# A change to a kernel

A Trainium2 kernel in raw Bass. Each change is traced through the code before it is run; then its result is given, and at the end why.

## The inputs

From the reference program:

~~~python
kernel_name = 'mk_macaron_d1_jaxref_r4_713f3a'
~~~

The reference program's inputs, by name, type and shape:

~~~text
L0_attn_x: float32 [8, 512, 256]
L0_attn_Wqkv: float32 [4, 768, 256]
L0_attn_bqkv: float32 [4, 768]
L0_attn_Wo: float32 [4, 256, 256]
L0_attn_bo: float32 [4, 256]
L0_ffn_Wc: float32 [256, 32, 4]
L0_ffn_bc: float32 [32, 4]
L0_ffn_W1: float32 [32, 4, 256, 32]
L0_ffn_b1: float32 [32, 4, 32]
L0_ffn_W2: float32 [32, 4, 256, 32]
L0_ffn_b2: float32 [32, 4, 256]
~~~

## The kernel

This version passes the check below. Parts that the changes do not touch are left out, as marked.

~~~python
from contextlib import ExitStack
import numpy as np
import concourse.bass as bass
from concourse import mybir
from concourse.alu_op_type import AluOpType as ALU
ACT = mybir.ActivationFunctionType
AX = mybir.AxisListType
F32 = mybir.dt.float32
BF16 = mybir.dt.bfloat16
P = 128
BANK = 512
D = 256
C = D // P
TOK = 4096
NT = TOK // P
GT = 32
NG = TOK // GT
G = P // GT
NX = 128
F = 32
J = P // F
NQ = NX // J
PARTS = 3
IT = 4
NI = NT // IT
SL = 4
GI = 2
EPS = 1e-5
BATCH = 8
DIL = 4
H = 16
HD = D // H
HC = P // HD
HB = 4
NB = H // HB
BRANCH_WEIGHT = 1.0 / DIL
HALF = 4
QK = 2
PAIRS = 6
def done(n):
    return n + 3
def slot_done(k, unit=1):
    return (k + 2) * unit
def prime(eng, *sems, by=2):
    for s in sems:
        eng.sem_inc(s, by)
def pipelined(eng, n, *stages, turn=2):
    most = max(lag for _, lag in stages)
    ahead = -(-most // turn) * turn
    def step(m, i, static=True):
        for f, lag in stages:
            if static and not 0 <= turn * m + i - lag < n:
                continue
            f(m + (i - lag) // turn, (i - lag) % turn)
    for v in range(ahead):
        step(v // turn, v % turn)
    with eng.Fori(0, (n - ahead) // turn) as k:
        for i in range(turn):
            step(k + ahead // turn, i, static=False)
    for v in range(n, n + most):
        step(v // turn, v % turn)
def ffn_stage(nc, tag, src, dst, wts, s_seen):
    parts_d = nc.dram_tensor(f"parts_{tag}", (NI, PARTS, GT, G, IT * D), BF16).ap()
# ... lines 64 to 68 left out
    with ExitStack() as ctx:
        def sb(name, shape, dt=F32):
            return ctx.enter_context(nc.sbuf_tensor(f"{name}_{tag}", shape, dt))
        def sem(name):
            return nc.alloc_semaphore(f"{name}_{tag}")
        def sems(name, n=2):
            return [sem(f"{name}{s}_") for s in range(n)]
        PT = sb("PT", [P, C, NX, NG])
        flat = PT[:, :, :, :].rearrange("p c x n -> p (c x n)")
        used = [0]
        def carve(names, *shape, dt=F32):
            n = int(np.prod(shape)) * (2 if dt == BF16 else 4) // 4
            v = flat[:, used[0]:used[0] + n]
            used[0] += n
            v = v.bitcast(dt) if dt != F32 else v
            return v.rearrange(f"p ({names}) -> p {names}", **dict(zip(names.split(), shape)))
        xin = carve("s t d", 4, IT, D)
        xn = carve("s t d", 2, IT, D)
        rest = carve("s t d", 2, IT, D)
        part = carve("n k t d", NI, PARTS, IT, D, dt=BF16)
        xT = carve("s c m", 2, C, IT * P)
        lg = carve("s g t", 2, IT * G, GT)
        choice3T = carve("s g k t", 2, IT * G, PARTS, GT, dt=BF16)
        choiceT = sb("choiceT", [P, TOK], BF16)
        choice = sb("choice", [PARTS * GT, NG, NX], BF16)
        wc = sb("wc", [P, C, NX])
        bc = sb("bc", [P, 1])
        tie = sb("tie", [P, GT])
        b1 = sb("b1", [P, NQ])
        b2 = sb("b2", [P, C, NX])
        idf = sb("idf", [P, P])
        idb = sb("idb", [P, P], BF16)
        jmask = sb("jmask", [P, J])
        st6 = sb("st6", [P, 2, IT, 6])
        mv = sb("mv", [P, 2, IT, 2])
        eps = sb("eps", [P, 1])
        std = sb("std", [P, 2, IT])
        rstd = sb("rstd", [P, 2, IT])
        mx = sb("mx", [P, 2, IT * G])
        w1 = sb("w1", [P, 2, C, P])
        w2 = sb("w2", [P, 2, D])
        hid = sb("hid", [P, 2, NG])
        QUAD = (C + 1) * J * NG
        shared = sb("shared", [P, 2 * (QUAD + G * D)])
        stack = shared[0:PARTS * GT, 0:SL * GI * G * D // 2].bitcast(BF16).rearrange(
            "p (s g d) -> p s g d", s=SL, d=D)
        quads = shared[:, 0:2 * QUAD].rearrange("p (s m) -> p s m", s=2)
        quad = quads[:, :, 0:C * J * NG].rearrange("p s (c j n) -> p s c j n", c=C, j=J)
        hbd = quads[:, :, C * J * NG:].rearrange("p s (j n) -> p s j n", j=J)
        grp = quads[:, :, 0:C * J * NG].rearrange("p s (g c x) -> p s g c x", g=G, c=C)
        back = shared[:, 2 * QUAD:].rearrange("p (s g d) -> p s g d", s=2, g=G)
        chf = sb("chf", [P, 2, P])
        xr = sb("xr", [P, 2, 2, D])
        xo = sb("xo", [P, 2, 2, D])
        PS = ctx.enter_context(nc.psum_tensor(f"PS_{tag}", [P, 8, BANK], F32))
        def two_banks(s):
            return PS[:, 2 * s:2 * s + 2, :]
        s_const, s_set = sem("const"), sem("set")
        s_x, s_stat, s_aggr, s_std, s_rstd, s_xn = (
            sems("x"), sem("stat"), sem("aggr"), sem("std"), sem("rstd"), sem("xn"))
        s_hi, s_rest, s_mid, s_lo, s_parts = sem("hi"), sem("rest"), sem("mid"), sem("lo"), sems("parts")
        s_tp, s_xT, s_lgp, s_lg, s_mx, s_choiceT = (
            sem("tp"), sem("xT"), sem("lgp"), sem("lg"), sem("mx"), sem("choiceT"))
        s_choice3T, s_turn, s_choice = sem("choice3T"), sem("turn"), sem("choice")
        s_stack, s_gat, s_gathered = sems("stack", SL), sem("gat"), sems("gathered", SL)
        s_quad, s_w1, s_w2, s_h, s_hid, s_hbd, s_y, s_ye = (
            sem("quad"), sems("w1"), sems("w2"), sem("h"), sem("hid"), sem("hbd"), sem("y"), sem("ye"))
        s_grp, s_bp, s_back, s_chf, s_sum, s_xr, s_xo, s_out = (
            sems("grp"), sem("bp"), sem("back"), sem("chf"), sem("sum"), sems("xr"), sem("xo"), sems("out"))
        consts = [(idf, wts["idf"]), (wc, wts["wc"]), (bc, wts["bc"]), (tie, wts["tie"])]
        late_consts = [(b1, wts["b1"]), (b2, wts["b2"]), (jmask, wts["jmask"])]
        CONST = 16 * len(consts)
        ALL_CONST = CONST + 16 * len(late_consts)
        def choice_turned(t):
            return t + 1 + 2 * IT
        def gathered(t):
            return t + 1 + SL
        block = ctx.enter_context(nc.Block())
        @block.sync
        def _(sp):
            prime(sp, *s_w1, *s_w2, *s_xr, *s_out, *s_parts, *s_stack, by=16)
            prime(sp, *s_x, by=16 * G)
            def load_x(k, s):
                sp.wait_ge(s_stat, done(2 * k + s - 2))
                for g in range(G):
                    sp.dma_start(xin[g::G, 2 * (k % 2) + s], src_items[2 * k + s, g]).then_inc(s_x[s], 16)
            def store_parts(k, s):
                sp.wait_ge(s_lo, done(2 * k + s))
                sp.sem_inc(s_seen, 1)
                sp.wait_ge(s_parts[s], slot_done(k - 1, 16))
                sp.dma_start(parts_items[2 * k + s], part[:, 2 * k + s].rearrange("p k t d -> p k (t d)")
                             ).then_inc(s_parts[s], 16)
# ... lines 161 to 175 left out
            def load_stack(k, i):
                n, part_of = 2 * k + i // 2, i % 2 * GI * G * D
                sp.dma_start(stack[:, i].rearrange("p g d -> p (g d)"),
                             parts_rows[n, :, part_of:part_of + GI * G * D]).then_inc(s_stack[i], 16)
            for s in range(2):
                store_parts(NI // 2 - 1, s)
            for i in range(SL):
                load_stack(0, i)
            for s in range(2):
                sp.wait_ge(s_parts[s], slot_done(NI // 2 - 1, 16))
            with sp.Fori(1, NT // GI // SL) as k:
                for i in range(SL):
                    sp.wait_ge(s_gat, gathered(GI * (SL * (k - 1) + i + 1) - 1))
                    load_stack(k, i)
            def load_w1(k, s):
                sp.wait_ge(s_h, done(2 * k + s - 2))
                sp.dma_start(w1[:, s], wts["w1"][2 * k + s]).then_inc(s_w1[s], 16)
            def load_w2(k, s):
                sp.wait_ge(s_y, done(2 * k + s - 2))
                sp.dma_start(w2[:, s], wts["w2"][2 * k + s]).then_inc(s_w2[s], 16)
            pipelined(sp, NQ, (load_w1, 0), (load_w2, 2))
            def load_xr(k, s):
                sp.dma_start(xr[:, s], src_pairs[2 * k + s]).then_inc(s_xr[s], 16)
            def store_xo(k, s):
                sp.wait_ge(s_xo, done(2 * (2 * k + s) + 1))
                sp.dma_start(dst_pairs[2 * k + s], xo[:, s]).then_inc(s_out[s], 16)
            for s in range(2):
                load_xr(0, s)
# ... lines 204 to 208 left out
                store_xo(NT // 4 - 1, s)
            for s in range(2):
                sp.wait_ge(s_out[s], slot_done(NT // 4 - 1, 16))
        @block.gpsimd
        def _(pool):
            prime(pool, s_rest, s_lo, s_grp[1])
            pool.memset(eps[:], EPS).then_inc(s_set, 1)
            pool.wait_ge(s_const, CONST)
            pool.tensor_copy(idb[:], idf[:]).then_inc(s_set, 1)
            def less_high(k, s):
                pool.wait_ge(s_hi, done(2 * k + s))
                pool.wait_ge(s_mid, done(2 * k + s - 2))
                pool.wait_ge(s_lo, done(2 * k + s - 2))
                pool.sem_inc(s_seen, 1)
                pool.tensor_tensor(rest[:, s], xn[:, s], part[:, 2 * k + s, 0], ALU.subtract
                                   ).then_inc(s_rest, 1)
            def low(k, s):
                pool.wait_ge(s_mid, done(2 * k + s))
                pool.wait_ge(s_rest, done(2 * k + s))
                pool.sem_inc(s_seen, 1)
                pool.tensor_tensor(part[:, 2 * k + s, 2], rest[:, s], part[:, 2 * k + s, 1],
                                   ALU.subtract).then_inc(s_lo, 1)
            pipelined(pool, NI, (less_high, 0), (low, 1))
            pool.wait_ge(s_ye, done(NQ - 1))
            with pool.Fori(0, NT // 2) as k:
                for s in range(2):
                    t = 2 * k + s
                    pool.wait_ge(s_bp, done(t - 2))
                    pool.sem_inc(s_seen, 1)
                    pool.tensor_tensor(
                        grp[:, s, :, 1, :].rearrange("p g x -> p x g"), PT[:, 1, :, bass.ds(t * G, G)],
                        b2[:, 1, :, None].broadcast_to([P, NX, G]), ALU.add).then_inc(s_grp[1], 1)
        @block.scalar
        def _(act):
            prime(act, s_std, s_hi, s_mid, s_xT, s_choice, s_hid, s_ye, s_back, s_chf)
            prime(act, *s_gathered[0::2], by=1)
            act.wait_ge(s_set, 1)
            def deviations(k, s):
                act.wait_ge(s_aggr, done(2 * k + s))
                act.wait_ge(s_rstd, done(2 * k + s - 2))
                act.activation(std[:, s], mv[:, s, :, 1], ACT.Sqrt, bias=eps[:, 0:1]
                               ).then_inc(s_std, 1)
            def high(k, s):
                act.wait_ge(s_xn, done(2 * k + s))
                act.activation(part[:, 2 * k + s, 0], xn[:, s], ACT.Copy).then_inc(s_hi, 1)
            def columns(k, s):
                act.wait_ge(s_tp, done(2 * k + s))
                act.wait_ge(s_lgp, done(2 * k + s - 2))
                act.activation(xT[:, s], two_banks(s), ACT.Copy).then_inc(s_xT, 1)
            def middle(k, s):
                act.wait_ge(s_rest, done(2 * k + s))
                act.activation(part[:, 2 * k + s, 1], rest[:, s], ACT.Copy).then_inc(s_mid, 1)
            def spread(h):
                def f(k, s):
                    t = IT * (2 * k + s) + h
                    act.wait_ge(s_turn, choice_turned(t))
                    act.activation(choice[:, bass.ds(t * G, G), :],
                                   PS[0:PARTS * GT, 6 + h % 2, :].rearrange("p (g x) -> p g x", g=G),
                                   ACT.Copy).then_inc(s_choice, 1)
                return f
            pipelined(act, NI, (deviations, 0), (high, 1), (columns, 1), (spread(0), 4), (spread(1), 4),
                      (middle, 2), (spread(2), 4), (spread(3), 4))
            with act.Fori(0, NT // SL) as k:
                for i in range(0, SL, 2):
                    act.wait_ge(s_gat, gathered(SL * k + i))
                    act.activation(PT[:, :, :, bass.ds((SL * k + i) * G, G)],
                                   two_banks(i).rearrange("p c (g x) -> p c x g", g=G),
                                   ACT.Copy).then_inc(s_gathered[i], 1)
            act.wait_ge(s_const, ALL_CONST)
            def hidden(k, s):
                act.wait_ge(s_h, done(2 * k + s))
                act.wait_ge(s_hbd, done(2 * k + s - 2))
                act.activation(hid[:, s], PS[:, 4 + s, 0:NG], ACT.Relu,
                               bias=b1[:, bass.ds(2 * k + s, 1)]).then_inc(s_hid, 1)
            def keep(k, s):
                q = 2 * k + s
                act.wait_ge(s_y, done(q))
                act.activation(PT[:, :, bass.ds(q * J, J), :],
                               two_banks(s).rearrange("p c (j n) -> p c j n", j=J),
                               ACT.Copy).then_inc(s_ye, 1)
            pipelined(act, NQ, (hidden, 0), (keep, 2))
            act.wait_ge(s_choiceT, done(NI - 1))
            with act.Fori(0, NT // 2) as k:
                for s in range(2):
                    t = 2 * k + s
                    act.wait_ge(s_sum, done(t - 2))
                    act.activation(chf[:, s], choiceT[:, bass.ds(t * P, P)], ACT.Copy).then_inc(s_chf, 1)
                    act.wait_ge(s_bp, done(t))
                    act.activation(back[:, s], two_banks(s).rearrange("p b (g d) -> p (b g) d", d=D),
                                   ACT.Copy).then_inc(s_back, 1)
        @block.vector
        def _(dve):
            prime(dve, s_choice3T, s_stat, s_aggr, s_rstd, s_xn, s_lg, s_mx, s_choiceT, s_quad,
                  s_hbd, s_grp[0], s_xo)
            prime(dve, *s_gathered[1::2], by=1)
            def stats(k, s):
                n = 2 * k + s
                dve.wait_ge(s_x[s], slot_done(k, 16 * G))
                for t in range(IT):
                    ins = dve.bn_stats(st6[:, s, t], xin[:, 2 * (k % 2) + s, t])
                ins.then_inc(s_stat, 1)
                dve.wait_ge(s_stat, done(n))
                dve.sem_inc(s_seen, 1)
                for t in range(IT):
                    ins = dve.bn_aggr(mv[:, s, t], st6[:, s, t])
                ins.then_inc(s_aggr, 1)
            def norm(k, s):
                n = 2 * k + s
                dve.wait_ge(s_std, done(n))
                dve.reciprocal(rstd[:, s], std[:, s]).then_inc(s_rstd, 1)
                dve.wait_ge(s_rstd, done(n))
                dve.wait_ge(s_tp, done(n - 2))
                dve.wait_ge(s_rest, done(n - 2))
                for t in range(IT):
                    ins = dve.tensor_scalar(xn[:, s, t], xin[:, 2 * (k % 2) + s, t], mv[:, s, t, 0:1],
                                            rstd[:, s, t:t + 1], ALU.subtract, ALU.mult)
                ins.then_inc(s_xn, 1)
            def choose(k, s):
# ... lines 327 to 331 left out
                ).then_inc(s_lg, 1)
                dve.wait_ge(s_lg, done(n))
                dve.tensor_reduce(mx[:, s], lg[:, s], AX.X, ALU.max).then_inc(s_mx, 1)
                dve.wait_ge(s_mx, done(n))
                dve.tensor_tensor(
                    choiceT[:, bass.ds(n * IT * P, IT * P)].rearrange("p (g t) -> p g t", t=GT),
                    lg[:, s], mx[:, s, :, None].broadcast_to([P, IT * G, GT]), ALU.is_equal
                ).then_inc(s_choiceT, 1)
                dve.wait_ge(s_choiceT, done(n))
                dve.wait_ge(s_turn, choice_turned(IT * (n - 1) - 1))
                dve.sem_inc(s_seen, 1)
                dve.tensor_copy(
                    choice3T[:, s],
                    choiceT[:, bass.ds(n * IT * P, IT * P)].rearrange("p (g t) -> p g t", t=GT)[:, :, None, :]
                    .broadcast_to([P, IT * G, PARTS, GT])).then_inc(s_choice3T, 1)
            pipelined(dve, NI, (stats, 0), (norm, 1), (choose, 3))
            with dve.Fori(0, NT // SL) as k:
                for i in range(1, SL, 2):
                    dve.wait_ge(s_gat, gathered(SL * k + i))
                    dve.tensor_copy(PT[:, :, :, bass.ds((SL * k + i) * G, G)],
                                    two_banks(i).rearrange("p c (g x) -> p c x g", g=G)
                                    ).then_inc(s_gathered[i], 1)
            def take(k, s):
                q = 2 * k + s
                dve.wait_ge(s_h, done(q - 2))
                dve.tensor_copy(quad[:, s].rearrange("p c j n -> p c (j n)"),
                                PT[:, :, bass.ds(q * J, J), :].rearrange("p c j n -> p c (j n)")
                                ).then_inc(s_quad, 1)
            def spread_hidden(k, s):
                dve.wait_ge(s_hid, done(2 * k + s))
                dve.wait_ge(s_y, done(2 * k + s - 2))
                dve.tensor_tensor(hbd[:, s], hid[:, s, None, :].broadcast_to([P, J, NG]),
                                  jmask[:, :, None].broadcast_to([P, J, NG]), ALU.mult
                                  ).then_inc(s_hbd, 1)
            for i in range(SL):
                dve.wait_ge(s_gathered[i], slot_done(NT // SL - 1))
            dve.wait_ge(s_const, ALL_CONST)
            pipelined(dve, NQ, (take, 0), (spread_hidden, 1))
            def group(k, i):
                t, s = SL * k + i, i % 2
                dve.wait_ge(s_bp, done(t - 2))
                dve.tensor_tensor(
                    grp[:, s, :, 0, :].rearrange("p g x -> p x g"), PT[:, 0, :, bass.ds(t * G, G)],
                    b2[:, 0, :, None].broadcast_to([P, NX, G]), ALU.add).then_inc(s_grp[0], 1)
            def result(k, i):
                dve.wait_ge(s_sum, done(SL * k + i))
                s, half = divmod(i, 2)
                dve.wait_ge(s_xr[s], slot_done(k, 16))
                dve.wait_ge(s_out[s], slot_done(k - 1, 16))
                dve.scalar_tensor_tensor(xo[:, s, half], PS[:, 6 + half, 0:D], 0.5, xr[:, s, half],
                                         ALU.mult, ALU.add).then_inc(s_xo, 1)
            dve.wait_ge(s_ye, done(NQ - 1))
            pipelined(dve, NT, (group, 0), (result, 2), turn=SL)
        @block.tensor
        def _(pe):
            prime(pe, s_turn, by=2 * IT)
            prime(pe, s_tp, s_lgp, s_h, s_y, s_bp, s_sum)
            prime(pe, s_gat, by=SL)
            pe.wait_ge(s_const, CONST)
            pe.wait_ge(s_set, 2)
            def transposes(k, s):
                pe.wait_ge(s_xn, done(2 * k + s))
                pe.wait_ge(s_xT, done(2 * k + s - 2))
                for c in range(C):
                    in_order = PS[:, 2 * s + c, :].rearrange("p (g j t) -> p j t g", g=G, j=IT)
                    for j in range(IT):
                        ins = pe.transpose(in_order[:, j], xn[:, s, j, c * P:(c + 1) * P], idf[:])
                ins.then_inc(s_tp, 1)
            def logits(k, s):
                pe.wait_ge(s_xT, done(2 * k + s))
                pe.wait_ge(s_lg, done(2 * k + s - 2))
                for c in range(C):
                    ins = pe.matmul(PS[:, 4 + s, :], wc[:, c], xT[:, s, c], start=c == 0, stop=c == C - 1)
                ins.then_inc(s_lgp, 1)
            def turns(h):
                def f(k, s):
                    t = IT * (2 * k + s) + h
                    pe.wait_ge(s_choice3T, done(2 * k + s))
                    pe.wait_ge(s_choice, done(t - 2))
                    for g in range(G):
                        ins = pe.matmul(PS[0:PARTS * GT, 6 + h % 2, g * NX:(g + 1) * NX],
                                        choice3T[:, s, h * G + g].rearrange("p k t -> p (k t)"),
                                        idb[:], start=True, stop=True)
                    ins.then_inc(s_turn, 1)
                return f
            pipelined(pe, NI, (transposes, 0), (turns(0), 3), (turns(1), 3), (logits, 1),
                      (turns(2), 3), (turns(3), 3))
            pe.wait_ge(s_choice, done(NT - 1))
            for s in range(2):
                pe.wait_ge(s_parts[s], slot_done(NI // 2 - 1, 16))
            with pe.Fori(0, NT // (GI * SL)) as k8:
                for i8 in range(GI * SL):
                    t, m, i = GI * SL * k8 + i8, i8 // GI, i8 % SL
                    if i8 % GI == 0:
                        pe.wait_ge(s_stack[m], slot_done(k8, 16))
                    pe.wait_ge(s_gathered[i], slot_done(GI * k8 + i8 // SL - 1))
                    for c in range(C):
                        for g in range(G):
                            ins = pe.matmul(PS[:, 2 * i + c, g * NX:(g + 1) * NX],
                                            stack[:, m, i8 % GI * G + g, c * P:(c + 1) * P],
                                            choice[:, t * G + g, :], start=True, stop=True)
                    ins.then_inc(s_gat, 1)
            def first_product(k, s):
                pe.wait_ge(s_quad, done(2 * k + s))
                pe.wait_ge(s_w1[s], slot_done(k, 16))
                pe.wait_ge(s_hid, done(2 * k + s - 2))
                for c in range(C):
                    for j in range(J):
                        ins = pe.matmul(PS[j * F:(j + 1) * F, 4 + s, 0:NG],
                                        w1[:, s, c, j * F:(j + 1) * F], quad[:, s, c, j],
                                        start=c == 0, stop=c == C - 1)
                ins.then_inc(s_h, 1)
            def second_product(k, s):
                pe.wait_ge(s_hbd, done(2 * k + s))
                pe.wait_ge(s_w2[s], slot_done(k, 16))
                pe.wait_ge(s_ye, done(2 * k + s - 2))
                for c in range(C):
                    ins = pe.matmul(PS[:, 2 * s + c, :], w2[:, s, c * P:(c + 1) * P],
                                    hbd[:, s].rearrange("p j n -> p (j n)"), start=True, stop=True)
                ins.then_inc(s_y, 1)
            pipelined(pe, NQ, (first_product, 0), (second_product, 2))
            def by_expert(k, s):
                for c in range(C):
                    pe.wait_ge(s_grp[c], done(2 * k + s))
                pe.wait_ge(s_back, done(2 * k + s - 2))
                for g in range(G):
                    for c in range(C):
                        at = (g % 2) * D + c * P
                        ins = pe.transpose(PS[:, 2 * s + g // 2, at:at + P], grp[:, s, g, c], idf[:])
                ins.then_inc(s_bp, 1)
            def to_tokens(k, s):
                pe.wait_ge(s_back, done(2 * k + s))
                pe.wait_ge(s_chf, done(2 * k + s))
                pe.wait_ge(s_xo, done(2 * k + s - 2))
                for g in range(G):
                    ins = pe.matmul(PS[g * GT:(g + 1) * GT, 6 + s, 0:D], chf[:, s, g * GT:(g + 1) * GT],
                                    back[:, s, g], start=True, stop=True)
                ins.then_inc(s_sum, 1)
            pipelined(pe, NT, (by_expert, 0), (to_tokens, 1))
def attention_stage(nc, src, dst, wts, s_seen):
    qk_d = nc.dram_tensor("qk_parts", (QK, DIL, C, 2, PARTS, P, BANK), BF16).ap()
# ... lines 473 to 477 left out
    with ExitStack() as ctx:
        def sb(name, shape, dt=F32):
            return ctx.enter_context(nc.sbuf_tensor(f"{name}_at", shape, dt))
        def sem(name):
            return nc.alloc_semaphore(f"{name}_at")
        def sems(name, n=2):
            return [sem(f"{name}{s}_") for s in range(n)]
        xnT = sb("xnT", [P, C, DIL, BATCH, P])
        stack = sb("stack", [PAIRS * HD, 2, QK, C, HC, BANK], BF16)
        tiles = "p c i b m -> p c (i b) m"
        xin = sb("xin", [P, 4, DIL, D])
        split = xin[:].rearrange("p s i d -> p (s i d)").bitcast(BF16)[:, 0:4 * PARTS * BANK].rearrange(
            "p (u r m) -> p u r m", u=4, r=PARTS)
# ... lines 491 to 506 left out
        low = sb("low", [P, 2, H])
# ... lines 508 to 514 left out
        xr = sb("xr", [P, 2, D])
        xrb = sb("xrb", [P, 2, D])
        xo = sb("xo", [P, 2, D])
        PS = ctx.enter_context(nc.psum_tensor("PS_at", [P, 8, BANK], F32))
        TURN, OUTB, MISC = NB, NB + 2, NB + 3
        s_const, s_set, s_x = sem("const"), sem("set"), sems("x")
        s_stat, s_aggr, s_std, s_rstd, s_xn, s_tp, s_xT = (
            sem("stat"), sem("aggr"), sem("std"), sem("rstd"), sem("xn"), sem("tp"), sem("xT"))
        s_wqk, s_p, s_hi, s_rest, s_mid, s_lo, s_split = (
            sems("wqk"), sem("p"), sem("hi"), sem("rest"), sem("mid"), sem("lo"), sems("split", 4))
# ... lines 525 to 530 left out
        s_proj, s_xr, s_xrb, s_xo, s_out = sem("proj"), sems("xr"), sem("xrb"), sem("xo"), sems("out")
        consts = [(idf, wts["idf"]), (wv, wts["wv"]), (wo, wts["wo"]),
                  (bqk, wts["bqk"]), (bv, wts["bv"]), (bo, wts["bo"])]
        CONST = 16 * len(consts)
        def bank_done(u):
            return u + 1 + 2 * NB
        def unit_done(u):
            return u + 1 + 4
# ... lines 539 to 543 left out
            def load_x(k, s):
                sp.wait_ge(s_stat, done(2 * k + s - 2))
                sp.dma_start(xin[:, 2 * (k % 2) + s], by_batch[2 * k + s]).then_inc(s_x[s], 16)
# ... lines 547 to 555 left out
            def store_split(k):
                for i in range(4):
                    f, a = divmod(i, 2)
                    sp.wait_ge(s_lo, done(4 * k + i))
                    sp.dma_start(qk_units[a, k, f], split[:, i]).then_inc(s_split[i], 16)
            def load_group(a, c, i, f):
                at = 0
                for n in range(PARTS, 0, -1):
                    first = (PARTS - n) * a
                    sp.dma_start(
                        stack[at * HD:(at + n) * HD, f, a, c].rearrange("p h m -> p (h m)"),
                        qk_rows[a, c, i, f, first * HD:(first + n) * HD, :]).then_inc(s_load[f], 16)
                    at += n
            def announce(k, f):
                sp.wait_ge(s_load[f], slot_done(k, 16 * QK * C * PARTS))
                sp.sem_inc(s_stacked, 1)
# ... lines 572 to 592 left out
            def load_xr(t, s, branch, b):
                sp.wait_ge(s_xrb, done(t - 2))
                sp.dma_start(xr[:, s], src_tiles[branch, b]).then_inc(s_xr[s], 16)
            def store_xo(t, s, branch, b):
                sp.wait_ge(s_xo, done(t))
                sp.dma_start(dst_tiles[branch, b], xo[:, s]).then_inc(s_out[s], 16)
            def rows(k, i):
                if not (isinstance(k, int) and k == 0 and i < 3):
                    j = i - 3
                    store_xo(8 * k + j, j % 2, k + j // 8, j % 8)
                if not (isinstance(k, int) and 8 * k + i >= NT):
                    load_xr(8 * k + i, i % 2, k + i // 8, i % 8)
# ... lines 605 to 620 left out
        def _(pool):
            prime(pool, s_lo, s_xs, s_xrb)
            pool.memset(eps[:], EPS).then_inc(s_set, 1)
            pool.memset(v[:], 0.0).then_inc(s_set, 1)
            pool.wait_ge(s_const, CONST)
            pool.tensor_scalar(bqk[:, 0], bqk[:, 0], -float(HD) ** -0.5, None, ALU.mult).then_inc(s_set, 1)
            pool.tensor_scalar(bo[:], bo[:], BRANCH_WEIGHT, None, ALU.mult).then_inc(s_set, 1)
            pool.wait_ge(s_set, 4)
            def low_part(k, i):
                pool.wait_ge(s_mid, done(4 * k + i))
                pool.tensor_tensor(split[:, i, (PARTS - 1) * (1 - i % 2)], y[:, i], split[:, i, 1],
                                   ALU.subtract).then_inc(s_lo, 1)
            pipelined(pool, 8 * DIL, (low_part, 0), turn=4)
            x_tiles = xnT[:].rearrange(tiles)
            def tile_columns(k, s):
                pool.wait_ge(s_vp, done(2 * k + s - 2))
                pool.sem_inc(s_seen, 1)
                pool.tensor_copy(xs[:, s], x_tiles[:, :, 2 * k + s, :]).then_inc(s_xs, 1)
            def residual(k, s):
                pool.wait_ge(s_xr[s], slot_done(k, 16))
                pool.wait_ge(s_xo, done(2 * k + s - 2))
                pool.sem_inc(s_seen, 1)
                pool.tensor_tensor(xrb[:, s], xr[:, s], bo[:, k // 4], ALU.add).then_inc(s_xrb, 1)
            pipelined(pool, NT, (tile_columns, 0), (residual, 2))
        @block.scalar
        def _(act):
            prime(act, s_std, s_xT)
            prime(act, s_hi, by=4)
            prime(act, s_exp, by=2 * NB)
            prime(act, s_pT[1], by=1)
            act.wait_ge(s_set, 2)
            def deviations(k, s):
                act.wait_ge(s_aggr, done(2 * k + s))
                act.wait_ge(s_rstd, done(2 * k + s - 2))
                act.activation(std[:, s], mv[:, s, :, 1], ACT.Sqrt, bias=eps[:, 0:1]
                               ).then_inc(s_std, 1)
            def columns(k, s):
                act.wait_ge(s_tp, done(2 * k + s))
                act.activation(xnT[:, :, :, 2 * k + s, :],
                               PS[:, 2 * s:2 * s + 2, :].rearrange("p c (i m) -> p c i m", i=DIL),
                               ACT.Copy).then_inc(s_xT, 1)
            pipelined(act, BATCH, (deviations, 0), (columns, 2))
            act.wait_ge(s_const, CONST)
            act.wait_ge(s_set, 4)
            def values(k, i):
                a = i % 2
                act.wait_ge(s_p, done(4 * k + i))
                act.wait_ge(s_split[i], slot_done(k - 1, 16))
                act.sem_inc(s_seen, 1)
                for result in (y[:, i], split[:, i, (PARTS - 1) * a]):
                    ins = act.activation(result, PS[:, 4 + i, :], ACT.Identity, bias=bqk[:, a, bass.ds(k, 1)],
                                         scale=1.0 if a else -float(HD) ** -0.5)
                ins.then_inc(s_hi, 1)
            pipelined(act, 8 * DIL, (values, 0), turn=4)
            def exps(j):
                def f(k, s):
                    u = NB * (2 * k + s) + j
                    act.wait_ge(s_low, bank_done(u))
                    act.wait_ge(s_turn, bank_done(u - 2 * NB))
                    act.wait_ge(s_scale, done(2 * k + s - 2))
                    for g in range(HB):
                        h = HB * j + g
                        ins = act.activation(prob[:, s, j, g], PS[:, j, g * P:(g + 1) * P], ACT.Exp,
                                             bias=low[:, s, h:h + 1], scale=-1.0,
                                             accum_out=total[:, s, h:h + 1])
                    ins.then_inc(s_exp, 1)
                return f
            def turned(j):
                def f(k, s):
                    act.wait_ge(s_turn, bank_done(NB * (2 * k + s) + j))
                    act.activation(probT[:, j].rearrange("p g q -> p (g q)"), PS[:, TURN + 1, :],
                                   ACT.Copy).then_inc(s_pT[1], 1)
                return f
            pipelined(act, NT, (exps(0), 0), (turned(1), 1), (exps(1), 0),
                      (exps(2), 0), (turned(3), 1), (exps(3), 0))
# ... lines 696 to 700 left out
            def stats(k, s):
                n = 2 * k + s
                dve.wait_ge(s_x[s], slot_done(k, 16))
                for t in range(DIL):
                    ins = dve.bn_stats(st6[:, s, t], xin[:, 2 * (k % 2) + s, t])
                ins.then_inc(s_stat, 1)
                dve.wait_ge(s_stat, done(n))
                dve.sem_inc(s_seen, 1)
                for t in range(DIL):
                    ins = dve.bn_aggr(mv[:, s, t], st6[:, s, t])
                ins.then_inc(s_aggr, 1)
            def norm(k, s):
                n = 2 * k + s
                dve.wait_ge(s_std, done(n))
                dve.reciprocal(rstd[:, s], std[:, s]).then_inc(s_rstd, 1)
                dve.wait_ge(s_rstd, done(n))
                dve.wait_ge(s_tp, done(n - 2))
                for t in range(DIL):
                    ins = dve.tensor_scalar(xn[:, s, t], xin[:, 2 * (k % 2) + s, t], mv[:, s, t, 0:1],
                                            rstd[:, s, t:t + 1], ALU.subtract, ALU.mult)
                ins.then_inc(s_xn, 1)
            pipelined(dve, BATCH, (stats, 0), (norm, 1))
            def rest(k, i):
                dve.wait_ge(s_hi, unit_done(4 * k + i))
                dve.tensor_tensor(y[:, i], y[:, i], split[:, i, (PARTS - 1) * (i % 2)], ALU.subtract
                                  ).then_inc(s_rest, 1)
            def middle(k, i):
                dve.wait_ge(s_rest, done(4 * k + i))
                dve.tensor_copy(split[:, i, 1], y[:, i]).then_inc(s_mid, 1)
            pipelined(dve, 8 * DIL, (rest, 0), (middle, 0), turn=4)
            def lows(j):
                def f(k, s):
                    u = NB * (2 * k + s) + j
                    dve.wait_ge(s_s, bank_done(u))
                    dve.wait_ge(s_exp, bank_done(u - 2 * NB))
                    dve.tensor_reduce(low[:, s, HB * j:HB * (j + 1)],
                                      PS[:, j, :].rearrange("p (g k) -> p g k", g=HB), AX.X, ALU.min
                                      ).then_inc(s_low, 1)
                return f
            def turned(j):
                def f(k, s):
                    dve.wait_ge(s_turn, bank_done(NB * (2 * k + s) + j))
                    dve.tensor_copy(probT[:, j].rearrange("p g q -> p (g q)"), PS[:, TURN, :]
                                    ).then_inc(s_pT[0], 1)
                return f
            def scales(k, s):
                n = 2 * k + s
                dve.wait_ge(s_exp, bank_done(NB * n + NB - 1))
                dve.wait_ge(s_wide, done(n - 2))
                dve.reciprocal(scale[:, s], total[:, s]).then_inc(s_scale, 1)
                dve.wait_ge(s_scale, done(n))
                dve.wait_ge(s_wideT, done(n - 2))
                dve.tensor_copy(scale_wide[:, s].rearrange("p (h d) -> p h d", h=H),
                                scale[:, s, :, None].broadcast_to([P, H, HD])).then_inc(s_wide, 1)
            def values(k, s):
                dve.wait_ge(s_vp, done(2 * k + s))
                dve.wait_ge(s_pv, done(2 * k + s - 2))
                for o in range(2):
                    odd = "p (h o d) -> p h o d"
                    ins = dve.tensor_tensor(
                        v[:, s].rearrange("p (h o) d -> p h o d", o=2)[:, :, o, o * HD:(o + 1) * HD],
                        PS[:, MISC, 0:D].rearrange(odd, o=2, d=HD)[:, :, o],
                        bv[:, k // 4].rearrange(odd, o=2, d=HD)[:, :, o], ALU.add)
                ins.then_inc(s_v, 1)
            def scaled(k, s):
                n = 2 * k + s
                dve.wait_ge(s_wideT, done(n))
                dve.wait_ge(s_oT, done(n - 1))
                dve.tensor_copy(scaleT[:], PS[:, OUTB, D:2 * D]).then_inc(s_scaleT, 1)
                dve.wait_ge(s_scaleT, done(n))
                dve.wait_ge(s_proj, done(n - 2))
                dve.tensor_tensor(oT[:, s], PS[:, OUTB, 0:D], scaleT[:], ALU.mult).then_inc(s_oT, 1)
            def result(k, s):
                dve.wait_ge(s_proj, done(2 * k + s))
                dve.wait_ge(s_xrb, done(2 * k + s))
                dve.wait_ge(s_out[s], slot_done(k - 1, 16))
                dve.scalar_tensor_tensor(xo[:, s], PS[:, MISC, D:2 * D], BRANCH_WEIGHT, xrb[:, s],
                                         ALU.mult, ALU.add).then_inc(s_xo, 1)
# ... lines 779 to 828 left out
            def turns(j):
                def f(k, s):
                    t = 2 * k + s
                    pe.wait_ge(s_exp, bank_done(NB * t + j))
                    pe.wait_ge(s_pT[j % 2], slot_done(2 * t + j // 2 - 1))
                    for g in range(HB):
                        ins = pe.transpose(PS[:, TURN + j % 2, g * P:(g + 1) * P], prob[:, s, j, g], idf[:])
                    ins.then_inc(s_turn, 1)
                return f
            def values(k, s):
                pe.wait_ge(s_xs, done(2 * k + s))
                pe.wait_ge(s_xo, done(2 * k + s - 2))
                for e in range(C):
                    ins = pe.matmul(PS[:, MISC, 0:D], xs[:, s, e], wv[:, k // 4, e], start=e == 0,
                                    stop=e == C - 1)
                ins.then_inc(s_vp, 1)
# ... lines 845 to 857 left out
            def scale_rows(k, s):
                pe.wait_ge(s_wide, done(2 * k + s))
                for c in range(C):
                    ins = pe.transpose(PS[:, OUTB, D + c * P:D + (c + 1) * P],
                                       scale_wide[:, s, c * P:(c + 1) * P], idf[:])
                ins.then_inc(s_wideT, 1)
            def project(k, s):
                pe.wait_ge(s_oT, done(2 * k + s))
                t = 2 * k + s
                pe.wait_ge(s_v, done(min(t + 1, NT - 1) if isinstance(k, int) else t + 1))
                for c in range(C):
                    ins = pe.matmul(PS[:, MISC, D:2 * D], oT[:, s, c * P:(c + 1) * P], wo[:, k // 4, c],
                                    start=c == 0, stop=c == C - 1)
                ins.then_inc(s_proj, 1)
# ... lines 872 to 874 left out
def macaron(nc, x, out, wts):
    x1 = nc.dram_tensor("x1", (TOK, D), F32).ap()
    x2 = nc.dram_tensor("x2", (TOK, D), F32).ap()
    with nc.semaphore("seen") as s_seen:
        with nc.cleanup_on_exit():
            ffn_stage(nc, "a", x, x1, wts, s_seen)
        with nc.cleanup_on_exit():
            attention_stage(nc, x1, x2, wts, s_seen)
        ffn_stage(nc, "b", x2, out, wts, s_seen)
_INS = ["x", "wc", "bc", "tie", "w1", "b1", "w2", "b2", "idf", "jmask", "wqk", "bqk", "wv", "bv",
        "wo", "bo"]
def kernel(L0_attn_x, L0_attn_Wqkv, L0_attn_bqkv, L0_attn_Wo, L0_attn_bo,
# ... lines 887 to 915 left out
    aps = {k: nc.dram_tensor(f"in_{k}", arrays[f"in_{k}"].shape, F32, kind="ExternalInput").ap()
           for k in _INS}
    out = nc.dram_tensor("out", (TOK, D), F32, kind="ExternalOutput").ap()
# ... lines 919 to 922 left out
~~~

## The check

Each version is built for the chip and then run in the instruction-level simulator with its race detector on. The run must end, and the outputs must be finite and agree with the reference within bounds. A version can fail by a data race, a semaphore race, a deadlock, NaN or inf, wrong values, a read of memory that it has not written, or a refusal by the build. The simulator fills memory that was never written with NaN and refuses most reads of bytes that still belong to an earlier tile.

## Change 1, to the kernel above

~~~diff
--- before.py
+++ after.py
@@ -7,6 +7,7 @@
 AX = mybir.AxisListType
 F32 = mybir.dt.float32
 BF16 = mybir.dt.bfloat16
+F32R = mybir.dt.float32r
 P = 128
 BANK = 512
 D = 256
@@ -90,7 +91,8 @@
         lg = carve("s g t", 2, IT * G, GT)
         choice3T = carve("s g k t", 2, IT * G, PARTS, GT, dt=BF16)
         choiceT = sb("choiceT", [P, TOK], BF16)
-        choice = sb("choice", [PARTS * GT, NG, NX], BF16)
+        choice_mem = sb("choice", [P, NG, NX], BF16)
+        choice = choice_mem[0:PARTS * GT]
         wc = sb("wc", [P, C, NX])
         bc = sb("bc", [P, 1])
         tie = sb("tie", [P, GT])
@@ -107,19 +109,25 @@
         mx = sb("mx", [P, 2, IT * G])
         w1 = sb("w1", [P, 2, C, P])
         w2 = sb("w2", [P, 2, D])
-        hid = sb("hid", [P, 2, NG])
-        QUAD = (C + 1) * J * NG
-        shared = sb("shared", [P, 2 * (QUAD + G * D)])
-        stack = shared[0:PARTS * GT, 0:SL * GI * G * D // 2].bitcast(BF16).rearrange(
-            "p (s g d) -> p s g d", s=SL, d=D)
-        quads = shared[:, 0:2 * QUAD].rearrange("p (s m) -> p s m", s=2)
-        quad = quads[:, :, 0:C * J * NG].rearrange("p s (c j n) -> p s c j n", c=C, j=J)
-        hbd = quads[:, :, C * J * NG:].rearrange("p s (j n) -> p s j n", j=J)
-        grp = quads[:, :, 0:C * J * NG].rearrange("p s (g c x) -> p s g c x", g=G, c=C)
-        back = shared[:, 2 * QUAD:].rearrange("p (s g d) -> p s g d", s=2, g=G)
+        stack = sb("stack", [PARTS * GT, SL, GI * G, D], BF16)
+        hbd, hbd_lo = sb("hbd", [P, 2, J, NG], F32R), sb("hbd_lo", [P, 2, J, NG], F32R)
+        w2_hi, w2_lo = sb("w2_hi", [P, 4, D], F32R), sb("w2_lo", [P, 4, D], F32R)
+        choice_f32 = choice_mem[:].rearrange("p g x -> p (g x)").bitcast(F32)
+        used[0] = 0
+        def late(names, *shape):
+            n = int(np.prod(shape))
+            v = choice_f32[:, used[0]:used[0] + n]
+            used[0] += n
+            return v.rearrange(f"p ({names}) -> p {names}", **dict(zip(names.split(), shape)))
+        quad = late("s c j n", 2, C, J, NG)
+        hid = late("s n", 4, NG)
+        hid_hi = late("s n", 4, NG)
+        grp = late("s g c x", 2, G, C, NX)
+        back = late("s g d", 2, G, D)
+        xr = late("s t d", 2, 2, D)
+        xo = quad.rearrange("p s c j n -> p (s c j n)")[:, 0:4 * D].rearrange(
+            "p (s t d) -> p s t d", s=2, t=2)
         chf = sb("chf", [P, 2, P])
-        xr = sb("xr", [P, 2, 2, D])
-        xo = sb("xo", [P, 2, 2, D])
         PS = ctx.enter_context(nc.psum_tensor(f"PS_{tag}", [P, 8, BANK], F32))
         def two_banks(s):
             return PS[:, 2 * s:2 * s + 2, :]
@@ -133,12 +141,15 @@
         s_stack, s_gat, s_gathered = sems("stack", SL), sem("gat"), sems("gathered", SL)
         s_quad, s_w1, s_w2, s_h, s_hid, s_hbd, s_y, s_ye = (
             sem("quad"), sems("w1"), sems("w2"), sem("h"), sem("hid"), sem("hbd"), sem("y"), sem("ye"))
+        s_hid_lo, s_hbd_lo, s_w2_hi, s_w2_lo = sem("hid_lo"), sem("hbd_lo"), sem("w2_hi"), sem("w2_lo")
         s_grp, s_bp, s_back, s_chf, s_sum, s_xr, s_xo, s_out = (
             sems("grp"), sem("bp"), sem("back"), sem("chf"), sem("sum"), sems("xr"), sem("xo"), sems("out"))
         consts = [(idf, wts["idf"]), (wc, wts["wc"]), (bc, wts["bc"]), (tie, wts["tie"])]
         late_consts = [(b1, wts["b1"]), (b2, wts["b2"]), (jmask, wts["jmask"])]
         CONST = 16 * len(consts)
         ALL_CONST = CONST + 16 * len(late_consts)
+        def quad_done(q):
+            return q + 1 + 4
         def choice_turned(t):
             return t + 1 + 2 * IT
         def gathered(t):
@@ -188,12 +199,12 @@
                     sp.wait_ge(s_gat, gathered(GI * (SL * (k - 1) + i + 1) - 1))
                     load_stack(k, i)
             def load_w1(k, s):
-                sp.wait_ge(s_h, done(2 * k + s - 2))
+                sp.wait_ge(s_h, quad_done(2 * k + s - 2))
                 sp.dma_start(w1[:, s], wts["w1"][2 * k + s]).then_inc(s_w1[s], 16)
             def load_w2(k, s):
-                sp.wait_ge(s_y, done(2 * k + s - 2))
+                sp.wait_ge(s_w2_lo, quad_done(2 * k + s - 2))
                 sp.dma_start(w2[:, s], wts["w2"][2 * k + s]).then_inc(s_w2[s], 16)
-            pipelined(sp, NQ, (load_w1, 0), (load_w2, 2))
+            pipelined(sp, NQ, (load_w1, 0), (load_w2, 0))
             def load_xr(k, s):
                 sp.dma_start(xr[:, s], src_pairs[2 * k + s]).then_inc(s_xr[s], 16)
             def store_xo(k, s):
@@ -212,6 +223,7 @@
         @block.gpsimd
         def _(pool):
             prime(pool, s_rest, s_lo, s_grp[1])
+            prime(pool, s_hbd_lo, by=4)
             pool.memset(eps[:], EPS).then_inc(s_set, 1)
             pool.wait_ge(s_const, CONST)
             pool.tensor_copy(idb[:], idf[:]).then_inc(s_set, 1)
@@ -229,7 +241,16 @@
                 pool.tensor_tensor(part[:, 2 * k + s, 2], rest[:, s], part[:, 2 * k + s, 1],
                                    ALU.subtract).then_inc(s_lo, 1)
             pipelined(pool, NI, (less_high, 0), (low, 1))
-            pool.wait_ge(s_ye, done(NQ - 1))
+            pool.wait_ge(s_const, ALL_CONST)
+            def spread_low(k, i):
+                pool.wait_ge(s_hid_lo, quad_done(4 * k + i))
+                pool.wait_ge(s_y, quad_done(4 * k + i - 2))
+                pool.sem_inc(s_seen, 1)
+                pool.tensor_tensor(hbd_lo[:, i % 2], hid[:, i, None, :].broadcast_to([P, J, NG]),
+                                   jmask[:, :, None].broadcast_to([P, J, NG]), ALU.mult
+                                   ).then_inc(s_hbd_lo, 1)
+            pipelined(pool, NQ, (spread_low, 0), turn=4)
+            pool.wait_ge(s_ye, quad_done(NQ - 1))
             with pool.Fori(0, NT // 2) as k:
                 for s in range(2):
                     t = 2 * k + s
@@ -240,7 +261,8 @@
                         b2[:, 1, :, None].broadcast_to([P, NX, G]), ALU.add).then_inc(s_grp[1], 1)
         @block.scalar
         def _(act):
-            prime(act, s_std, s_hi, s_mid, s_xT, s_choice, s_hid, s_ye, s_back, s_chf)
+            prime(act, s_std, s_hi, s_mid, s_xT, s_choice, s_back, s_chf)
+            prime(act, s_hid, s_w2_hi, s_ye, by=4)
             prime(act, *s_gathered[0::2], by=1)
             act.wait_ge(s_set, 1)
             def deviations(k, s):
@@ -275,18 +297,28 @@
                                    two_banks(i).rearrange("p c (g x) -> p c x g", g=G),
                                    ACT.Copy).then_inc(s_gathered[i], 1)
             act.wait_ge(s_const, ALL_CONST)
-            def hidden(k, s):
-                act.wait_ge(s_h, done(2 * k + s))
-                act.wait_ge(s_hbd, done(2 * k + s - 2))
-                act.activation(hid[:, s], PS[:, 4 + s, 0:NG], ACT.Relu,
-                               bias=b1[:, bass.ds(2 * k + s, 1)]).then_inc(s_hid, 1)
-            def keep(k, s):
-                q = 2 * k + s
-                act.wait_ge(s_y, done(q))
+            def hidden(k, i):
+                q = 4 * k + i
+                act.wait_ge(s_h, quad_done(q))
+                act.wait_ge(s_hbd_lo, quad_done(q - 4))
+                act.wait_ge(s_hbd, quad_done(q - 4))
+                act.sem_inc(s_seen, 1)
+                for values in (hid[:, i], hid_hi[:, i].bitcast(F32R)):
+                    ins = act.activation(values, PS[:, 4 + i, 0:NG], ACT.Relu, bias=b1[:, bass.ds(q, 1)])
+                ins.then_inc(s_hid, 1)
+            def high_weights(k, i):
+                act.wait_ge(s_w2[i % 2], slot_done(2 * k + i // 2, 16))
+                act.wait_ge(s_y, quad_done(4 * k + i - 4))
+                act.sem_inc(s_seen, 1)
+                act.activation(w2_hi[:, i], w2[:, i % 2], ACT.Copy).then_inc(s_w2_hi, 1)
+            def keep(k, i):
+                q = 4 * k + i
+                act.wait_ge(s_y, quad_done(q))
                 act.activation(PT[:, :, bass.ds(q * J, J), :],
-                               two_banks(s).rearrange("p c (j n) -> p c j n", j=J),
+                               two_banks(i % 2).rearrange("p c (j n) -> p c j n", j=J),
                                ACT.Copy).then_inc(s_ye, 1)
-            pipelined(act, NQ, (hidden, 0), (keep, 2))
+            act.wait_ge(s_gat, gathered(NT - 1))
+            pipelined(act, NQ, (hidden, 0), (high_weights, 0), (keep, 2), turn=4)
             act.wait_ge(s_choiceT, done(NI - 1))
             with act.Fori(0, NT // 2) as k:
                 for s in range(2):
@@ -298,8 +330,9 @@
                                    ACT.Copy).then_inc(s_back, 1)
         @block.vector
         def _(dve):
-            prime(dve, s_choice3T, s_stat, s_aggr, s_rstd, s_xn, s_lg, s_mx, s_choiceT, s_quad,
-                  s_hbd, s_grp[0], s_xo)
+            prime(dve, s_choice3T, s_stat, s_aggr, s_rstd, s_xn, s_lg, s_mx, s_choiceT,
+                  s_grp[0], s_xo)
+            prime(dve, s_quad, s_hid_lo, s_hbd, s_w2_lo, by=4)
             prime(dve, *s_gathered[1::2], by=1)
             def stats(k, s):
                 n = 2 * k + s
@@ -351,22 +384,28 @@
                     dve.tensor_copy(PT[:, :, :, bass.ds((SL * k + i) * G, G)],
                                     two_banks(i).rearrange("p c (g x) -> p c x g", g=G)
                                     ).then_inc(s_gathered[i], 1)
-            def take(k, s):
-                q = 2 * k + s
-                dve.wait_ge(s_h, done(q - 2))
-                dve.tensor_copy(quad[:, s].rearrange("p c j n -> p c (j n)"),
+            def take(k, i):
+                q = 4 * k + i
+                dve.wait_ge(s_h, quad_done(q - 2))
+                dve.tensor_copy(quad[:, i % 2].rearrange("p c j n -> p c (j n)"),
                                 PT[:, :, bass.ds(q * J, J), :].rearrange("p c j n -> p c (j n)")
                                 ).then_inc(s_quad, 1)
-            def spread_hidden(k, s):
-                dve.wait_ge(s_hid, done(2 * k + s))
-                dve.wait_ge(s_y, done(2 * k + s - 2))
-                dve.tensor_tensor(hbd[:, s], hid[:, s, None, :].broadcast_to([P, J, NG]),
+            def low_hidden(k, i):
+                dve.wait_ge(s_hid, quad_done(4 * k + i))
+                dve.tensor_tensor(hid[:, i], hid[:, i], hid_hi[:, i], ALU.subtract).then_inc(s_hid_lo, 1)
+            def low_weights(k, i):
+                dve.wait_ge(s_w2_hi, quad_done(4 * k + i))
+                dve.tensor_tensor(w2_lo[:, i], w2[:, i % 2], w2_hi[:, i].bitcast(F32), ALU.subtract
+                                  ).then_inc(s_w2_lo, 1)
+            def spread_high(k, i):
+                dve.wait_ge(s_y, quad_done(4 * k + i - 2))
+                dve.tensor_tensor(hbd[:, i % 2], hid_hi[:, i, None, :].broadcast_to([P, J, NG]),
                                   jmask[:, :, None].broadcast_to([P, J, NG]), ALU.mult
                                   ).then_inc(s_hbd, 1)
             for i in range(SL):
                 dve.wait_ge(s_gathered[i], slot_done(NT // SL - 1))
             dve.wait_ge(s_const, ALL_CONST)
-            pipelined(dve, NQ, (take, 0), (spread_hidden, 1))
+            pipelined(dve, NQ, (take, 0), (low_hidden, 1), (spread_high, 1), (low_weights, 1), turn=4)
             def group(k, i):
                 t, s = SL * k + i, i % 2
                 dve.wait_ge(s_bp, done(t - 2))
@@ -380,12 +419,13 @@
                 dve.wait_ge(s_out[s], slot_done(k - 1, 16))
                 dve.scalar_tensor_tensor(xo[:, s, half], PS[:, 6 + half, 0:D], 0.5, xr[:, s, half],
                                          ALU.mult, ALU.add).then_inc(s_xo, 1)
-            dve.wait_ge(s_ye, done(NQ - 1))
+            dve.wait_ge(s_ye, quad_done(NQ - 1))
             pipelined(dve, NT, (group, 0), (result, 2), turn=SL)
         @block.tensor
         def _(pe):
             prime(pe, s_turn, by=2 * IT)
-            prime(pe, s_tp, s_lgp, s_h, s_y, s_bp, s_sum)
+            prime(pe, s_tp, s_lgp, s_bp, s_sum)
+            prime(pe, s_h, s_y, by=4)
             prime(pe, s_gat, by=SL)
             pe.wait_ge(s_const, CONST)
             pe.wait_ge(s_set, 2)
@@ -431,25 +471,32 @@
                                             stack[:, m, i8 % GI * G + g, c * P:(c + 1) * P],
                                             choice[:, t * G + g, :], start=True, stop=True)
                     ins.then_inc(s_gat, 1)
-            def first_product(k, s):
-                pe.wait_ge(s_quad, done(2 * k + s))
-                pe.wait_ge(s_w1[s], slot_done(k, 16))
-                pe.wait_ge(s_hid, done(2 * k + s - 2))
+            def first_product(k, i):
+                pe.wait_ge(s_quad, quad_done(4 * k + i))
+                pe.wait_ge(s_w1[i % 2], slot_done(2 * k + i // 2, 16))
+                pe.wait_ge(s_hid, quad_done(4 * k + i - 4))
                 for c in range(C):
                     for j in range(J):
-                        ins = pe.matmul(PS[j * F:(j + 1) * F, 4 + s, 0:NG],
-                                        w1[:, s, c, j * F:(j + 1) * F], quad[:, s, c, j],
+                        ins = pe.matmul(PS[j * F:(j + 1) * F, 4 + i, 0:NG],
+                                        w1[:, i % 2, c, j * F:(j + 1) * F], quad[:, i % 2, c, j],
                                         start=c == 0, stop=c == C - 1)
                 ins.then_inc(s_h, 1)
-            def second_product(k, s):
-                pe.wait_ge(s_hbd, done(2 * k + s))
-                pe.wait_ge(s_w2[s], slot_done(k, 16))
-                pe.wait_ge(s_ye, done(2 * k + s - 2))
+            def second_product(k, i):
+                q, s = 4 * k + i, i % 2
+                pe.wait_ge(s_hbd, quad_done(q))
+                pe.wait_ge(s_hbd_lo, quad_done(q))
+                pe.wait_ge(s_w2_lo, quad_done(q))
+                pe.wait_ge(s_ye, quad_done(q - 2))
+                high, low = (h[:, i % 2].rearrange("p j n -> p (j n)") for h in (hbd, hbd_lo))
                 for c in range(C):
-                    ins = pe.matmul(PS[:, 2 * s + c, :], w2[:, s, c * P:(c + 1) * P],
-                                    hbd[:, s].rearrange("p j n -> p (j n)"), start=True, stop=True)
+                    w_high, w_low = (w[:, i, c * P:(c + 1) * P] for w in (w2_hi, w2_lo))
+                    pe.matmul(PS[:, 2 * s + c, :], w_high, high, start=True, stop=False)
+                    pe.matmul(PS[:, 2 * s + c, :], w_high, low, start=False, stop=False)
+                    ins = pe.matmul(PS[:, 2 * s + c, :], w_low, high, start=False, stop=True)
                 ins.then_inc(s_y, 1)
-            pipelined(pe, NQ, (first_product, 0), (second_product, 2))
+            for i in range(SL):
+                pe.wait_ge(s_gathered[i], slot_done(NT // SL - 1))
+            pipelined(pe, NQ, (first_product, 0), (second_product, 2), turn=4)
             def by_expert(k, s):
                 for c in range(C):
                     pe.wait_ge(s_grp[c], done(2 * k + s))
~~~

### Trace

1. Diff in order:
- `F32R` is named.
- `choice` becomes partitions 0..95 of `choice_mem`, [128, 128, 128] BF16.
- `shared`, `hid`, `xr` and `xo` lose their own allocations. `stack`, `hbd`, `hbd_lo`, `w2_hi` and `w2_lo` gain theirs. `quad`, `hid`, `hid_hi`, `grp`, `back` and `xr` are carved from `choice_mem`, and `xo` overlays `quad`.
- Four semaphores are added, and `quad_done(q) = q + 5`.
- SP: the w1 and w2 waits change, and w2's lag goes from 2 to 0.
- GpSimd: `spread_low` is added.
- ScalarE: `hidden` writes two copies, `high_weights` is added, and there is a new wait on `s_gat`.
- VectorE: `low_hidden`, `low_weights` and `spread_high` are added.
- TensorE: `first_product` uses banks 4..7, `second_product` makes three matmuls per bank, and waits on `s_gathered` are added.

2. Carving inside `choice_mem`. It has 128*128*2 = 32768 bytes per partition, or 8192 words. `quad` takes 2*2*4*128 = 2048, `hid` 512, `hid_hi` 512, `grp` 2048, `back` 2048 and `xr` 1024. The sum is 8192, an exact fit. `xo` uses 1024 of `quad`'s 2048 words.

3. Does any late buffer overwrite `choice` while the gather still reads it? ScalarE waits `s_gat` for `gathered(31)` = 36; prime 4 plus 32 increments gives 36. VectorE waits all four `s_gathered` for `slot_done(7)` = 9, which is prime 1 plus 8. SP's first `load_xr` follows `load_w2` for q = 31, which waits `s_w2_lo` for q = 29; that increment follows `s_w2_hi`, and so ScalarE's wait on 36. `grp` waits `s_ye`. The old `choice` is dead in each case.

4. `xo` over `quad`. `result` follows `s_ye` for q = 31. VectorE has also taken `s_hid` of 31 in `low_hidden`, and ScalarE issued that only after `s_h` of 31. The last `quad` read is therefore ordered before the first `xo` write.

5. PSUM. `first_product` now writes banks 4..7, which the gather also used. The new TensorE loop waits every `s_gathered` for 9, so the evacuations are finished. For q = 4 the wait is `s_hid` for `quad_done(0)` = 5, met by prime 4 plus hidden 0, which frees bank 4. `second_product` at q waits `s_ye` for q - 2 and covers banks 0,1 or 2,3. Its matmuls run start, middle, stop in one bank per `c`, with no other group open there.

6. Slots of the split operands. `hid` slot i at q waits `s_hbd_lo` and `s_hbd` for q - 4, so both readers are past. `low_hidden` subtracts in place after `s_hid`. `spread_low` waits `s_hid_lo`, then `s_y` for q - 2 frees `hbd_lo[q%2]`; `spread_high` has the same `s_y` wait. `w2_hi[i]` waits `s_y` for q - 4, and `w2_lo[i]` inherits that through `s_w2_hi`. `w2[s]` is reloaded after `s_w2_lo` for q - 2, which follows both readers. These orders hold.

7. Can the queues stall? At q = 0 the waits are `quad_done(-2)` = 3 and `quad_done(-4)` = 1, under the prime of 4. At a middle step q, TensorE runs first(q), then second(q-2); second needs `s_w2_lo`(q-2), issued in VectorE's step q-1, and `s_ye`(q-4), issued in ScalarE's step q-2. ScalarE's `keep(q-2)` needs second(q-2). That needs first(q), which needs `take(q)` with `s_h`(q-2) and `s_hid`(q-4). Each of these dependences goes to an earlier step or an earlier place in the same step. At the end `pipelined` runs v = 32, 33 for lag 2, so q = 30 and 31 drain. No cycle appears.

8. Operands. `w2_hi`, `w2_lo`, `hbd` and `hbd_lo` are written as F32R before being used in matmul, and both sides of each matmul have that type. GpSimd touches SBUF only. The dropped low*low term is small. The Trainium skill does not give F32R's rounding; nothing printed shows a wrong value.

9. Does SBUF still hold the stage? Removed per partition: `hid` 1024, `shared` 2*(1536+1024)*4 = 20480, `xr` 4096 and `xo` 4096, together 29696. Added: `stack` 4*8*256*2 = 16384, and four tensors of 4096 = 16384, together 32768. The growth is 3072 bytes, so the total has to be formed.
- `PT` 2*128*128*4 = 131072.
- `choiceT` 8192, running 139264.
- `choice_mem` 32768, running 172032.
- `stack` 16384, running 188416.
- `hbd`, `hbd_lo`, `w2_hi`, `w2_lo` 16384, running 204800.
- `wc` 1024 and `b2` 1024, running 206848.
- `w1` 2048 and `w2` 2048, running 210944.
- `chf` 1024, running 211968.
- `idf` 512 and `idb` 256, running 212736.
- `bc` 4, `tie` 128, `b1` 128, `jmask` 16, `st6` 192, `mv` 64, `eps` 4, `std` 32, `rstd` 32, `mx` 128: 728, total 213464.

10. The limit. The Trainium skill's SBUF page gives 224 KiB active less 16 KiB of descriptor scratch, about 208 KiB: 229376 - 16384 = 212992 bytes. The new total is 472 bytes over, before any alignment. The old total was 213464 - 3072 = 210392, which is 2600 bytes under, consistent with the passing version.

11. Can something in the total be released early or overlap? Every `sb` enters the same `ExitStack` and lives to the end of `ffn_stage`; the carves of `PT` and `choice_mem` add nothing. Partition count does not shrink a reservation, so `stack` on 96 partitions costs its 16384 bytes on every partition. The left-out lines of this stage printed around the allocations precede the `ExitStack` or lie in engine bodies. The construction of `nc` is not printed, so a smaller scratch there cannot be excluded.

12. Ranking. Waits, slots and banks close; the riskiest run-time alias, the late buffers in `choice_mem`, is closed by `act.wait_ge(s_gat, gathered(NT - 1))` and VectorE's `s_gathered` waits. The space overrun of 472 bytes would be met before any instruction runs, on every schedule. The forecast is a refusal by the build for lack of SBUF, with doubt only over the exact size of the reserve.

Verdict before the run: the build refuses it (chance of passing: 30 in 100).

### Result

The version was refused by the build.

~~~text
AssertionError: ran out of SBUF while allocating tensor chf_a (dt.float32[128, 2, 128]); need 1024B, have 320B (base=229024, top=229344)
  line 966, in kernel: macaron(nc, aps.pop("x"), out, aps)
  line 927, in macaron: ffn_stage(nc, "a", x, x1, wts, s_seen)
  line 130, in ffn_stage: chf = sb("chf", [P, 2, P])
  line 72, in sb: return ctx.enter_context(nc.sbuf_tensor(f"{name}_{tag}", shape, dt))
~~~

## Trying a fix

Step 10 found this shortage in total; the message puts it at `chf_a`: 1024 bytes needed against 229344 - 229024 = 320, so 704 missing. `chf` is the last SBUF allocation, and `quad` has 1024 words beyond `xo`, dead when `chf` is used.

~~~diff
--- before.py
+++ after.py
@@ -128,5 +128,6 @@
         xo = quad.rearrange("p s c j n -> p (s c j n)")[:, 0:4 * D].rearrange(
             "p (s t d) -> p s t d", s=2, t=2)
-        chf = sb("chf", [P, 2, P])
+        chf = quad.rearrange("p s c j n -> p (s c j n)")[:, 4 * D:4 * D + 2 * P].rearrange(
+            "p (s x) -> p s x", s=2)
         PS = ctx.enter_context(nc.psum_tensor(f"PS_{tag}", [P, 8, BANK], F32))
         def two_banks(s):
~~~

The allocations now end at 229024, under 229344. `chf` takes words 1024 to 1279 of the 2048 in `quad`, beside `xo` in 0 to 1023. ScalarE writes it only after `hidden` has waited for the last `s_h`, which follows every read of `quad`, so the new alias is ordered. The remaining doubt is a fault of the F32R products, their operand checks or their precision, which the refusal hid. Chance of passing: 82 in 100.

The patched version passed the check.

The pass confirms that the stage fits once `chf` costs no bytes of its own; it does not prove the order on a chip, where the patched version was not run. The patch cures the fault: all of the split products stay, and no wait is added. It gives up only words of `quad` that nothing else used after the products. Stage "b" calls the same `ffn_stage`, so no other place needs mending.

## Why change 1 failed

Every tensor made by `sb` holds its bytes on all partitions to the end of `ffn_stage`, so their padded sum, together with what is already reserved, must not pass the allocator's top. That top comes from the message; the active size on the Trainium skill's SBUF page, 229376 bytes, lies 32 bytes above it. Before the change the sum was 3072 bytes smaller and ended at 226976, and those 2368 spare bytes protected the stage.

On a chip. The build refuses this version, so no program exists and nothing reaches a chip.

The trace in hindsight. Steps 9 and 10 decided it: the itemised 213464 bytes set against the limit.

Two margins miss the allocator's figures. Step 10, "472 bytes over", repeated in step 12: the message gives 1024 - 320 = 704. Step 10, "2600 bytes under": the passing kernel had 2368 spare by the message's base and top. Step 10's arithmetic is right for a limit of 212992 with no padding, and it said "before any alignment". Before `chf` the list gives 212440 and the message 229024, a difference of 16584, or 16384 plus 200; the printed code does not itemise those 200 bytes.

That difference is large enough to hold the whole reserve, so nothing in the message points to the smaller one that step 11 could not exclude. Step 2 had already named the spare: "`xo` uses 1024 of `quad`'s 2048 words". Step 4's order, the last `quad` read before the late writes, carries the repair, though `chf` is written by ScalarE and rests on that engine's own wait for `s_h`.

To carry over. When a change adds SBUF allocations to a nearly full stage, for instance by giving overlaid buffers bytes of their own, add up every allocation per partition in bytes and compare with the active size less the reserve. Allow for padding, and see whether a late small buffer can reuse one that is already dead.
